# A change to a kernel

A Trainium2 kernel in raw Bass. Each change is traced through the code before it is run; then its result is given, and at the end why.

## The inputs

From the reference program:

~~~python
kernel_name = 'mk_cond_seq_d2_seqx_r4_692fa3'
~~~

The reference program's inputs, by name, type and shape:

~~~text
x: float32 [16, 256, 256]
cond_1024: float32 [16, 256]
mask_BxS_bk1: bool [16, 256]
L0_cond_g1: float32 [256]
L0_cond_g2: float32 [256]
L0_cond_w_qkv: float32 [256, 768]
L0_cond_b_qkv: float32 [768]
L0_cond_w_ao: float32 [256, 256]
L0_cond_b_ao: float32 [256]
L0_cond_w_fc: float32 [256, 2048]
L0_cond_b_fc: float32 [2048]
L0_cond_w_fo: float32 [1024, 256]
L0_cond_b_fo: float32 [256]
L0_cond_w_t1: float32 [256, 512]
L0_cond_b_t1: float32 [512]
L0_cond_w_t2: float32 [256, 1024]
L0_cond_b_t2: float32 [1024]
L1_cond_qkv_w: float32 [768, 256]
L1_cond_qkv_b: float32 [768]
L1_cond_proj_w: float32 [256, 256]
L1_cond_proj_b: float32 [256]
L1_cond_fc1_w: float32 [1024, 256]
L1_cond_fc1_b: float32 [1024]
L1_cond_fc2_w: float32 [256, 1024]
L1_cond_fc2_b: float32 [256]
L1_cond_ada_w: float32 [1536, 256]
L1_cond_ada_b: float32 [1536]
~~~

## The kernel

This version passes the check below. Parts that the changes do not touch are left out, as marked.

~~~python
from contextlib import ExitStack
import numpy as np
import concourse.bass as bass
from concourse import mybir
F32 = mybir.dt.float32
F16 = mybir.dt.float16
U8 = mybir.dt.uint8
ALU = mybir.AluOpType
ACT = mybir.ActivationFunctionType
AX = mybir.AxisListType
P = 128
SEQS, TOK, D, HEADS = 16, 256, 256, 16
HD = D // HEADS
TT = TOK // P
KT = D // P
HID = 4 * D
HT = HID // P
PAIRS = HEADS // 2
ROWS = 64
PARTS = ROWS // HD
MAX_SLOT, MASK_SLOT = 3 * HD, 3 * HD + 2
MAX_UNIT = 64.0
MASK_UNIT = 63232.0
EPS = (float(np.finfo(np.float32).eps), 1e-6)
# ... lines 25 to 43 stand in the diff
        steps += [("hid", HT - 1)]
    else:
        n = HT // 2
        for m in range(n + 2):
# ... lines 48 to 87 stand in the diff
    with ctx:
        def sb(name, shape, dt=F32):
            return ctx.enter_context(nc.sbuf_tensor(name, shape, dt))
# ... lines 91 to 93 left out
        def sem(name):
            if name not in sems:
                sems[name] = ctx.enter_context(nc.semaphore(name))
            return sems[name]
        weights = {}
        chunks = []
        for name, kts, n in (("qkv0", KT, 3 * D), ("ao0", KT, D), ("fc0", KT, 2 * HID), ("fo0", HT, D),
                             ("qkv1", KT, 3 * D), ("ao1", KT, D), ("fc1", KT, HID), ("fo1", HT, D)):
            hi, lo = sb(f"w_{name}_hi", [P, kts, n], F16), sb(f"w_{name}_lo", [P, kts, n], F16)
            weights[name] = (hi, lo)
            src = a[name].rearrange("(k p) n -> p k n", p=P)
            step = max(1, 2048 // n)
# ... lines 106 to 112 stand in the diff
            return 0.5 if chunks[n][0] in ("fo0", "fo1") else 1.0
        def staged(n):
            k, c = chunks[n][2].shape[1:]
            return stage[n % STAGES][:, 0:k * c].rearrange("p (k n) -> p k n", k=k)
        id32, id16 = sb("id32", [P, P]), sb("id16", [P, P], F16)
        consts = sb("consts", [P, 4, TT])
        b_row = sb("b_row", [P, 8 * D])
        b_qkv = (b_row[:, 0:3 * D], b_row[:, 5 * D:8 * D])
# ... lines 121 to 128 left out
        probs = sb("probs", [P, PRING, KT, TOK])
# ... lines 130 to 132 left out
        w_t1 = flat_probs[:, KT * 6 * D:KT * 8 * D].rearrange("p (k n) -> p k n", k=KT)
        w_t2 = [r[:].rearrange("p t c -> p (t c)") for r in (rope_c, rope_s)]
        t1 = sb("t1", [P, 4, SEQS])
        t1_tanh, t1_act = sb("t1_tanh", [P, 2, SEQS]), sb("t1_act", [P, 2, SEQS])
# ... lines 137 to 154 stand in the diff
            rs[s] = sb(f"rs_{s}", [P, 7, TT])
            xn[s] = sb(f"xn_{s}", [P, TT, D])
# ... lines 157 to 176 stand in the diff
        pS = [bank("pS0"), bank("pS1")]
        pX = [bank("pX0"), bank("pX1")]
# ... lines 179 to 184 stand in the diff
            return ap.rearrange("p a b -> p (a b)")
        def over_tiles(ap):
            return ap.unsqueeze(1).to_broadcast([P, TT, ap.shape[-1]])
        class Chain:
            def __init__(self, eng, name, before=0):
                self.eng, self.sem, self.n = eng, sem(name), before
            def link(self, ins):
                ins.then_inc(self.sem, 1)
# ... lines 193 to 200 stand in the diff
            with eng.Fori(2, SEQS - 1) as i:
                for step in iteration(i):
                    do(*step)
            for i in range(SEQS - 1, SEQS + 2):
                for step in iteration(i):
                    do(*step)
        def not_first(s):
            return not (type(s) is int and s == 0)
        def not_last(s):
            return not (type(s) is int and s == SEQS - 1)
# ... lines 211 to 214 left out
        def _(sp):
            sp.dma_start(cond[:], a["cond"].rearrange("(k p) s -> p k s", p=P)).then_inc(sem("cond_in"), 16)
            sp.dma_start(b_col[:], a["b_col"]).then_inc(sem("cols_in"), 16)
            sp.dma_start(w_t1, a["t1"].rearrange("(k p) n -> p k n", p=P)).then_inc(sem("t1_in"), 16)
# ... lines 219 to 225 stand in the diff
                sp.dma_start(staged(n), chunks[n][1]).then_inc(sem(f"stage{n}_in"), 16)
            sp.dma_start(b_row[:], a["b_row"]).then_inc(sem("rows_in"), 16)
            sp.dma_start(rope[:], a["rope"].rearrange("(t p) c -> p t c", p=P)).then_inc(sem("rope_in"), 16)
            def load_mod(stream, layer, s):
# ... lines 230 to 242 stand in the diff
            sp.dma_start(gates_dram, gates[:]).then_inc(sem("gates_out"), 16)
            sp.wait_ge(sem("mods_out"), 16)
            sp.wait_ge(sem("gates_out"), 16)
# ... lines 246 to 265 stand in the diff
        def _(pool):
            start = Chain(pool, "pool_start")
            start.link(pool.memset(id32[:], 0.0))
            start.link(pool.affine_select(out=id32[:], in_=id32[:], compare_op=ALU.not_equal, fill=1.0, base=0,
# ... lines 270 to 272 left out
            pool.tensor_copy(id16[:], id32[:]).then_inc(sem("ids_made"), 1)
            def rstd(s, layer, seq, job):
# ... lines 275 to 284 left out
                c.link(pool.tensor_tensor(r[:, 4], r[:, 3], r[:, 3], ALU.mult))
                c.link(pool.tensor_tensor(r[:, 5], r[:, 4], r[:, 2], ALU.mult))
                c.link(pool.tensor_tensor(r[:, 4], r[:, 5], consts[:, 0], ALU.mult))
# ... lines 288 to 302 stand in the diff
                    pool.wait_ge(sem("rope_in"), 16)
                for t in range(TT):
# ... lines 305 to 307 left out
                    pool.tensor_tensor(rope_c[:, t].rearrange("p (h c) -> p h c", c=HD), x, cos,
                                       ALU.mult).then_inc(sem("a0_rope"), 1)
                    xp = qk32[:, t].rearrange("p (h i two) -> p h i two", i=HD // 2, two=2)
                    sp_ = rope_s[:, t].rearrange("p (h i two) -> p h i two", i=HD // 2, two=2)
                    for e in range(2):
                        sin = rope[:, t, HD + 8 * e:HD + 8 * e + 8].unsqueeze(1).to_broadcast(
                            [P, 2 * HEADS, HD // 2])
                        pool.tensor_tensor(sp_[:, :, :, e], xp[:, :, :, 1 - e], sin,
                                           ALU.mult).then_inc(sem("a0_rope"), 1)
# ... lines 317 to 326 left out
        def _(act):
# ... lines 328 to 331 left out
            def split_weights(n):
                act.wait_ge(sem(f"stage{n % STAGES}_in"), 16 * (n // STAGES + 1))
                act.activation(chunks[n][2], staged(n), ACT.Copy, scale=halving(n)).then_inc(sem("w_hi"), 1)
            for n in range(last_chunk["ao0"]):
                split_weights(n)
            def modulate(s, layer, seq, job):
                act.wait_ge(sem(f"{s}_turned"), job + 1)
                act.wait_ge(sem(f"mod_{s}{layer}_in"), 16 * (seq + 1))
                m = mod[s, layer]
# ... lines 341 to 368 stand in the diff
                    if h >= PRING:
# ... lines 370 to 383 stand in the diff
                    act.wait_ge(sem("f0_fc"), HT * s + m + 1)
                    if m >= 2:
                        act.wait_ge(sem("f0_hid_lo"), HT * s + m - 1)
                    act.activation(act_work[:, m % 2, 0], pF[m % 2][:, TOK:2 * TOK], ACT.Tanh, scale=0.5,
                                   bias=half_bg[:, m:m + 1]).then_inc(sem("f0_gate"), 1)
                    act.activation(act_work[:, m % 2, 1], pF[m % 2][:, TOK:2 * TOK], ACT.Identity,
                                   bias=b_col[:, HT + m:HT + m + 1]).then_inc(sem("f0_gate"), 1)
                elif stream == "f" and kind == "fc":
# ... lines 392 to 395 left out
                    for j in range(2):
                        act.activation(xs1[:, m % 2, j], pF[m % 2][:, j * TOK:(j + 1) * TOK], ACT.Identity,
                                       bias=b_col[:, 16 + 2 * m + j:17 + 2 * m + j]).then_inc(sem("f1_xs"), 1)
# ... lines 399 to 405 left out
            walk(act, do)
        @block.vector
# ... lines 408 to 417 stand in the diff
            dve.tensor_tensor(cond_silu[:], cond_silu[:], cond[:], ALU.mult).then_inc(sem("cond_silu"), 1)
            dve.wait_ge(sem("cols_in"), 16)
            dve.tensor_scalar(half_bg[:], b_col[:, HT:2 * HT], 0.5, None, ALU.mult).then_inc(sem("half_bg"), 1)
            dve.wait_ge(sem("t1_mm"), 1)
            for m in range(4):
                dve.tensor_scalar(t1[:, m], pS[0][:, m * SEQS:(m + 1) * SEQS], b_col[:, 24 + m:25 + m], None,
                                  ALU.add).then_inc(sem("t1_made"), 1)
# ... lines 425 to 428 left out
            dve.tensor_tensor(t1_act[:], t1_act[:], t1[:, 0:2], ALU.mult).then_inc(sem("t1_act"), 1)
            dve.wait_ge(sem("t2_mm"), 1)
            for m in range(8):
                dve.tensor_scalar(tp[:, m], pS[1][:, m * SEQS:(m + 1) * SEQS], b_col[:, 28 + m:29 + m], None,
                                  ALU.add).then_inc(sem("tp_made"), 1)
            dve.wait_ge(sem("ada_mm"), 1)
            for m in range(12):
                dve.tensor_scalar(ada[:, m], pX[0][:, m * SEQS:(m + 1) * SEQS], b_col[:, 36 + m:37 + m], None,
                                  ALU.add).then_inc(sem("ada_made"), 1)
# ... lines 438 to 440 left out
            for k in range(KT):
                for st in range(2):
# ... lines 443 to 445 left out
                    c.link(dve.tensor_copy(mods[:, :, 4 * st + 2 + k], tp[:, 4 * st + k]))
                    c.link(dve.tensor_scalar(mods[:, :, 8 + 4 * st + k], ada[:, 6 * st + 2 + k], 1.0, None,
                                             ALU.add))
# ... lines 449 to 460 stand in the diff
                    ins.then_inc(sem("gates_made"), 1)
            def split_weights(n):
                dve.wait_ge(sem("w_hi"), n + 1)
                dve.scalar_tensor_tensor(out=chunks[n][3], in0=staged(n), scalar=halving(n), in1=chunks[n][2],
                                         op0=ALU.mult, op1=ALU.subtract).then_inc(sem("w_split"), 1)
# ... lines 466 to 468 left out
            def stats(s, layer, seq, job):
                x = source[s, layer]
                if (s, layer) == ("a", 0):
                    dve.wait_ge(sem("x_in"), 16 * (seq + 1))
# ... lines 473 to 479 stand in the diff
                dve.memset(settled[:], 0.0)
                for t in range(TT):
                    dve.bn_aggr(mv[s][:, t], bn6[s][:, t]).then_inc(sem(f"{s}_moments"), 1)
            def norm(s, layer, seq, job):
                dve.wait_ge(sem(f"{s}_moments"), TT * (job + 1))
                dve.wait_ge(sem(f"{s}_rstd"), job + 1)
                for t in range(TT):
                    r = rs[s][:, 6, t:t + 1]
                    if layer == 0:
                        ins = dve.tensor_scalar(xn[s][:, t], source[s, layer][:, t], r, None, ALU.mult)
                    else:
                        ins = dve.tensor_scalar(xn[s][:, t], source[s, layer][:, t], mv[s][:, t, 0:1], r,
                                                ALU.subtract, ALU.mult)
                    ins.then_inc(sem(f"{s}_xn"), 1)
            def split(s, job):
                dve.wait_ge(sem(f"{s}_h32"), KT * (job + 1))
                dve.tensor_copy(hhi[s][:], h32[s][:]).then_inc(sem(f"{s}_hhi"), 1)
# ... lines 497 to 524 stand in the diff
                elif kind == "norm":
                    norm(stream, layer, s, job)
                elif kind == "split":
# ... lines 528 to 534 stand in the diff
                else:
# ... lines 536 to 551 stand in the diff
                            dve.wait_ge(sem("a0_rope"), 3 * TT * s + 3 * (t + 1))
                            ins = dve.tensor_tensor(qkr[:, t], rope_c[:, t], rope_s[:, t], ALU.add)
                        else:
                            dve.wait_ge(sem("a_qk"), TT * job + t + 1)
                            dve.wait_ge(sem("valid_in"), 16 * (s + 1))
# ... lines 557 to 563 stand in the diff
                        dve.memset(qs, 0.0).then_inc(sem("a_slots"), 1)
                        dve.memset(ks, 0.0).then_inc(sem("a_slots"), 1)
                    else:
                        v = valid[:].unsqueeze(2).to_broadcast([P, TT, HEADS])
                        dve.tensor_scalar(qs, v, MASK_UNIT, None, ALU.mult).then_inc(sem("a_slots"), 1)
                        dve.tensor_scalar(ks, v, MASK_UNIT, -MASK_UNIT, ALU.mult, ALU.add).then_inc(
                            sem("a_slots"), 1)
                    for t in range(TT):
                        dve.wait_ge(sem("a_qkr"), TT * job + t + 1)
                        both = []
                        for rows, c0, again, lo in ((q_rows, 0, 2, 1), (k_rows, D, 1, 2)):
# ... lines 575 to 577 left out
                            dve.tensor_copy(part[:, :, 0:again + 1:again],
                                            x.unsqueeze(2).to_broadcast([P, HEADS, 2, HD])).then_inc(
# ... lines 580 to 584 left out
                elif kind == "score":
                    _, t, p = step
# ... lines 587 to 590 left out
                elif kind == "max":
# ... lines 592 to 596 left out
                    dve.tensor_scalar(hi, m, 1 / MAX_UNIT, None, ALU.mult).then_inc(sem("a_max_hi"), 1)
                    dve.wait_ge(sem("a_max_hi"), TT * job + t + 1)
# ... lines 599 to 617 stand in the diff
                if kind != "hid":
                    return
# ... lines 620 to 623 left out
                dve.scalar_tensor_tensor(out=work[:, 0], in0=work[:, 0], scalar=1.0, in1=work[:, 1], op0=ALU.add,
                                         op1=ALU.mult).then_inc(sem("f0_silu"), 1)
                dve.wait_ge(sem("f0_silu"), n)
                dve.scalar_tensor_tensor(out=work[:, 0], in0=pF[m % 2][:, 0:TOK], scalar=b_col[:, m:m + 1],
                                         in1=work[:, 0], op0=ALU.add, op1=ALU.mult).then_inc(sem("f0_hid"), 1)
# ... lines 629 to 655 left out
        def _(pe):
            def small(dst, w, x, n, arrived, signal):
                pe.wait_ge(sem(arrived), 16 * (KT if arrived == "t2_in" else 1))
                for m in range(n):
                    for k in range(KT):
                        ins = pe.matmul(dst[:, m * SEQS:(m + 1) * SEQS], w[k][:, m * P:(m + 1) * P], x[:, k],
                                        start=(k == 0), stop=(k == KT - 1))
                ins.then_inc(sem(signal), 1)
# ... lines 664 to 671 left out
            for st in range(2):
                for k in range(KT):
                    ins = pe.transpose(pX[1][0:SEQS, D * st + P * k:D * st + P * (k + 1)],
                                       ada[:, 6 * st + 4 + k], id32[:])
            ins.then_inc(sem("gates_mm"), 1)
# ... lines 677 to 683 stand in the diff
                        ins = pe.transpose(turned[s][:, k * TOK + t * P:k * TOK + (t + 1) * P],
                                           xn[s][:, t, k * P:(k + 1) * P], id32[:])
                ins.then_inc(sem(f"{s}_turned"), 1)
            def three(dst, terms):
                todo = [(l, r) for lh, ll, rh, rl in terms for l, r in ((lh, rh), (lh, rl), (ll, rh))]
                for n, (l, r) in enumerate(todo):
                    ins = pe.matmul(dst, l, r, start=(n == 0), stop=(n == len(todo) - 1))
                return ins
            def weights_ready(name, s):
                if static_start(s):
                    pe.wait_ge(sem("w_split"), last_chunk[name])
            def by_tokens(dst, hi, lo, w, t, cols, kts=KT):
                wh, wl = weights[w]
                tok = slice(t * P, (t + 1) * P)
                return three(dst, [(hi[:, k, tok], lo[:, k, tok], wh[:, k, cols], wl[:, k, cols])
                                   for k in range(kts)])
            def by_features(dst, s, w, m):
                wh, wl = weights[w]
# ... lines 702 to 708 stand in the diff
                ins.then_inc(sem("a_rows_turned"), 1)
            def do(stream, step, layer, s, job):
                kind = step if type(step) in (str, int) else step[0]
                if stream == "w":
                    return
                if kind == "norm":
                    turn_normed(stream, job)
                elif kind == "qkv":
                    weights_ready(f"qkv{layer}", s)
# ... lines 718 to 741 stand in the diff
                    pe.wait_ge(sem("a_max_slots"), TT * job + t + 1)
                    turn_rows(q_rows, t, 4 + t)
                elif kind == "exp":
# ... lines 745 to 756 stand in the diff
                    g = step[1]
                    pe.wait_ge(sem("a_exp"), HEADS * job + 4 * g + 4)
                    if g == 2:
                        pe.wait_ge(sem("a_oT"), 2 * job + 1)
                    for k in range(KT):
# ... lines 762 to 790 stand in the diff
                    if m == 0:
                        weights_ready(f"fc{layer}", s)
                        pe.wait_ge(sem("f_h"), job + 1)
                    if layer == 0:
# ... lines 795 to 797 left out
                        by_features(pF[m % 2][:, TOK:2 * TOK], "f", "fc0", HT + m).then_inc(sem("f0_fc"), 1)
                    else:
# ... lines 800 to 802 left out
                        by_features(pF[m % 2][:, TOK:2 * TOK], "f", "fc1", 2 * m + 1).then_inc(sem("f1_fc"), 1)
# ... lines 804 to 809 left out
                              HT).then_inc(sem("f_fo"), 1)
# ... lines 811 to 816 left out
def kernel(**inputs):
# ... lines 818 to 820 left out
    def rows(n, *names):
        row = np.concatenate([v[k] for k in names])
        return np.broadcast_to(row, (n, row.size))
    def cols(*names):
# ... lines 825 to 850 left out
~~~

## The check

Each version is built for the chip and then run in the instruction-level simulator with its race detector on. The run must end, and the outputs must be finite and agree with the reference within bounds. A version can fail by a data race, a semaphore race, a deadlock, NaN or inf, wrong values, a read of memory that it has not written, or a refusal by the build. The simulator fills memory that was never written with NaN and refuses most reads of bytes that still belong to an earlier tile.

## Change 1, to the kernel above

~~~diff
--- before.py
+++ after.py
@@ -25,19 +25,25 @@
 SCALE = HD ** -0.5
 GELU_C, GELU_A = float(np.sqrt(2.0 / np.pi)), 0.044715
 PRING = 8
-def attention_steps():
-    steps = ["stats", "norm", "split", "qkv", "rot", "slots", "turn"]
-    for t in range(TT):
-        steps += [("score", t, p) for p in range(PAIRS)] + [("max", t)]
+def spread(steps, begin, end):
+    return [(begin + (end - begin) * n / max(1, len(steps) - 1), s) for n, s in enumerate(steps)]
+def front_steps():
+    steps = [(0.0, "stats"), (0.07, "norm"), (0.12, "split"), (0.16, "qkv"), (0.22, "rot"), (0.27, "slots"),
+             (0.32, "turn")]
+    steps += spread([("score", 0, p) for p in range(PAIRS)] + [("max", 0)], 0.38, 0.67)
+    return steps + spread([("score", 1, p) for p in range(PAIRS)] + [("max", 1)], 0.68, 0.97)
+def back_steps():
+    steps = []
     for h in range(HEADS):
         steps.append(("exp", h))
         if h % 4 == 1 and h > 4:
             steps.append(("values", h // 4 - 1))
         if h == 10:
-            steps.append(("heads", 0))
-    return steps + [("values", 3), ("heads", 1), "on", "on_turn", "proj", "res"]
+            steps.append(("evict", 0))
+    steps = spread(steps + [("values", 3), ("evict", 1)], 0.0, 0.7)
+    return steps + [(0.74, "heads"), (0.78, "on"), (0.83, "on_turn"), (0.9, "proj"), (0.96, "res")]
 def ffn_steps(layer):
-    steps = ["stats", "norm", "split"]
+    steps = []
     if layer == 0:
         for m in range(HT):
             steps += [("fc", m)] + ([("hid", m - 1)] if m else [])
@@ -48,40 +54,29 @@
             steps += [("fc", m)] if m < n else []
             steps += [("arg", m - 1)] if 1 <= m <= n else []
             steps += [("hid", m - 2)] if m >= 2 else []
-    return steps + [("fo", 0), ("fo", 1), "res"]
-def merged(attention, ffn):
-    if not attention or not ffn:
-        return [("a", s) for s in attention] + [("f", s) for s in ffn]
-    out, k = [], 0
-    for n, s in enumerate(attention):
-        out.append(("a", s))
-        while k < len(ffn) and (k + 1) * len(attention) <= (n + 1) * len(ffn):
-            out.append(("f", ffn[k]))
-            k += 1
-    return out + [("f", s) for s in ffn[k:]]
+    steps = [(0.01, "stats"), (0.08, "norm"), (0.13, "split")] + spread(steps, 0.18, 0.84)
+    return steps + [(0.87, ("fo", 0)), (0.93, ("fo", 1)), (0.98, "res")]
 def job0(s):
     return 0 if type(s) is int and s == 0 else s * 2 - 1
 def job1(s):
     return 2 * SEQS - 1 if type(s) is int and s == SEQS - 1 else s * 2 + 2
-def iteration(i, first_weights=()):
+def iteration(u, first_weights=()):
     out = []
-    full = type(i) is not int
-    a0 = full or i < SEQS
-    f1 = full or 2 <= i
-    a1 = full or 1 <= i <= SEQS
-    f0 = full or i < SEQS
-    for slot, (has_a, la, sa, ja, has_f, lf, sf, jf) in enumerate((
-        (a0, 0, i, job0, f1, 1, i - 2, job1),
-        (a1, 1, i - 1, job1, f0, 0, i, job0),
+    for slot, jobs in enumerate((
+        (("b", 1, u - 2), ("a", 0, u), ("f", 0, u - 1)),
+        (("b", 0, u), ("a", 1, u - 1), ("f", 1, u - 2)),
     )):
-        steps = merged(attention_steps() if has_a else [], ffn_steps(lf) if has_f else [])
-        todo = list(first_weights[slot]) if first_weights else []
-        for n, (stream, step) in enumerate(steps):
-            if todo and n % 3 == 1:
-                out.append(("w", todo.pop(0), 0, 0, 0))
-            layer, s, j = (la, sa, ja) if stream == "a" else (lf, sf, jf)
-            out.append((stream, step, layer, s, j(s)))
-        out += [("w", k, 0, 0, 0) for k in todo]
+        placed = []
+        for stream, layer, s in jobs:
+            if type(u) is int and not 0 <= s < SEQS:
+                continue
+            steps = {"a": front_steps, "b": back_steps}[stream]() if stream != "f" else ffn_steps(layer)
+            job = (job1 if layer else job0)(s)
+            placed += [(at, (stream, step, layer, s, job)) for at, step in steps]
+        if first_weights:
+            placed += spread([("w", k, 0, 0, 0) for k in first_weights[slot]], 0.05, 0.9)
+        placed.sort(key=lambda x: x[0])
+        out += [x for _, x in placed]
     return out
 def build(nc, a, out):
     ctx = ExitStack()
@@ -106,7 +101,7 @@
             for k in range(0, kts, step):
                 e = min(k + step, kts)
                 chunks.append((name, src[:, k:e, :], hi[:, k:e, :], lo[:, k:e, :]))
-        STAGES = 3
+        STAGES = 2
         stage = [sb(f"stage{n}", [P, 2048]) for n in range(STAGES)]
         last_chunk = {name: n + 1 for n, (name, *_) in enumerate(chunks)}
         def halving(n):
@@ -137,18 +132,18 @@
         tp = sb("tp", [P, 8, SEQS])
         ada = sb("ada", [P, 12, SEQS])
         mask8, mods = sb("mask8", [P, SEQS, TT], U8), sb("mods", [P, SEQS, 18])
-        gate_b = sb("gate_b", [SEQS, 2 * D])
+        gate_bias = sb("gate_bias", [SEQS, 2 * D])
         gates = sb("gates", [SEQS, 4 * D])
         mods_dram = nc.dram_tensor("mods_dram", (SEQS, P, 18), F32, kind="Internal").ap()
         gates_dram = nc.dram_tensor("gates_dram", (SEQS, 4 * D), F32, kind="Internal").ap()
         mod = {("a", 0): sb("mod_a0", [P, 4]), ("a", 1): sb("mod_a1", [P, 4]),
                ("f", 0): sb("mod_f0", [P, 4]), ("f", 1): sb("mod_f1", [P, 4])}
         valid = sb("valid", [P, TT])
-        gate = {"a": sb("gate_a", [P, 2, D]), "f": sb("gate_f", [P, 2, D])}
+        gate = {"b": sb("gate_b", [P, 2, D]), "f": sb("gate_f", [P, 2, D])}
         x0, x1, x2, x3, y = (sb(n, [P, TT, D]) for n in ("x0", "x1", "x2", "x3", "y"))
         source = {("a", 0): x0, ("f", 0): x1, ("a", 1): x2, ("f", 1): x3}
-        target = {("a", 0): x1, ("f", 0): x2, ("a", 1): x3, ("f", 1): y}
-        bn6, mv, rs, xn, h32, hhi, hlo, xb, gated = {}, {}, {}, {}, {}, {}, {}, {}, {}
+        target = {("b", 0): x1, ("f", 0): x2, ("b", 1): x3, ("f", 1): y}
+        bn6, mv, rs, xn, h32, hhi, hlo, xb = {}, {}, {}, {}, {}, {}, {}, {}
         for s in "af":
             bn6[s] = sb(f"bn6_{s}", [P, TT, 6])
             mv[s] = sb(f"mv_{s}", [P, TT, 2])
@@ -157,20 +152,25 @@
             h32[s] = sb(f"h32_{s}", [P, KT, TOK])
             hhi[s] = sb(f"hhi_{s}", [P, KT, TOK], F16)
             hlo[s] = sb(f"hlo_{s}", [P, KT, TOK], F16)
-            xb[s] = sb(f"xb_{s}", [P, TT, D])
-            gated[s] = xn[s]
+        for key in ("b", 0), ("b", 1), ("f", 0):
+            xb[key] = sb(f"xb_{key[0]}{key[1]}", [P, TT, D])
+        xb["f", 1] = xb["f", 0]
         settled = sb("settled", [P, 1])
         qk32 = sb("qk32", [P, TT, 2 * D])
         qkr = rope_c
         q_rows = sb("q_rows", [P, TT, HEADS, ROWS], F16)
         k_rows = sb("k_rows", [P, TT, HEADS, ROWS], F16)
-        qT = sb("qT", [P, PAIRS, TOK], F16)
-        kT = sb("kT", [P, PAIRS, 2, TOK], F16)
-        v_ones = sb("v_ones", [P, TT, HEADS, 2 * HD])
+        qT = [sb("qT", [P, PAIRS, TOK], F16)[:],
+              stage[1][:, 0:1024].bitcast(F16).rearrange("p (r t) -> p r t", r=PAIRS)]
+        kT = [sb("kT", [P, PAIRS, 2, TOK], F16)[:],
+              stage[0][:, :].bitcast(F16).rearrange("p (r e t) -> p r e t", r=PAIRS, e=2)]
+        v_ones = [sb("v_ones", [P, TT, HEADS, 2 * HD])[:],
+                  stage[1][:, 1024:2048].rearrange("p (t h c) -> p t h c", t=TT, h=HEADS)]
         neg_max = sb("neg_max", [P, TT, HEADS])
         oT = sb("oT", [P, 2, 2, TOK])
         den = sb("den", [P, TT, HEADS, 1])
         on = sb("on", [P, TT, D])
+        gated = {"b": on, "f": xn["f"]}
         ohi, olo = sb("ohi", [P, KT, TOK], F16), sb("olo", [P, KT, TOK], F16)
         xs1, act_work = sb("xs1", [P, 2, 2, TOK]), sb("act_work", [P, 2, 2, TOK])
         hid_hi, hid_lo = sb("hid_hi", [P, HT, TOK], F16), sb("hid_lo", [P, HT, TOK], F16)
@@ -179,6 +179,7 @@
         pV, pT = bank("pV"), bank("pT")
         pF = [bank("pF0"), bank("pF1")]
         turned = {"a": pT, "f": pF[0]}
+        rows_bank = [pS[0], pS[1], pT, pS[1], pT, pT]
         def tiles(ap, n=2):
             return ap.rearrange("p (t c) -> p t c", t=n)
         def flat(ap):
@@ -193,8 +194,8 @@
                 self.n = self.n + 1
                 self.eng.wait_ge(self.sem, self.n)
         def walk(eng, do, loop=True):
-            lw = [list(range(last_chunk["ao0"], last_chunk["fo0"])),
-                  list(range(last_chunk["fo0"], len(chunks)))]
+            lw = [list(range(last_chunk["ao0"], last_chunk["fc0"])),
+                  list(range(last_chunk["fc0"], len(chunks))) + ["end"]]
             for i in range(2):
                 for step in iteration(i, lw if i == 0 else ()):
                     do(*step)
@@ -219,7 +220,7 @@
             for k in range(KT):
                 sp.dma_start(w_t2[k], a["t2"][k * P:(k + 1) * P, :]).then_inc(sem("t2_in"), 16)
             sp.dma_start(mask8[:], a["mask"]).then_inc(sem("mask_in"), 16)
-            sp.dma_start(gate_b[:], a["gate_b"]).then_inc(sem("gate_b_in"), 16)
+            sp.dma_start(gate_bias[:], a["gate_b"]).then_inc(sem("gate_bias_in"), 16)
             sp.dma_start(w_ada, a["ada"].rearrange("(k p) n -> p k n", p=P)).then_inc(sem("ada_in"), 16)
             sp.dma_start(x0[:], a["x"][0].rearrange("(t p) d -> p t d", p=P)).then_inc(sem("x_in"), 16)
             for n in range(STAGES):
@@ -230,13 +231,13 @@
                 col = 8 * layer + (4 if stream == "f" else 0)
                 sp.dma_start(mod[stream, layer][:], mods_dram[s, :, col:col + 4]).then_inc(
                     sem(f"mod_{stream}{layer}_in"), 16)
-                if layer:
-                    c = 0 if stream == "a" else 2 * D
-                    sp.dma_start(gate[stream][:].rearrange("p g d -> p (g d)"),
-                                 gates_dram[s, c:c + 2 * D].partition_broadcast(P)).then_inc(
-                                     sem(f"gate_{stream}_in"), 16)
-                    if stream == "a":
-                        sp.dma_start(valid[:], mods_dram[s, :, 16:18]).then_inc(sem("valid_in"), 16)
+                if (stream, layer) == ("a", 1):
+                    sp.dma_start(valid[:], mods_dram[s, :, 16:18]).then_inc(sem("valid_in"), 16)
+            def load_gate(stream, s):
+                c = 0 if stream == "b" else 2 * D
+                sp.dma_start(gate[stream][:].rearrange("p g d -> p (g d)"),
+                             gates_dram[s, c:c + 2 * D].partition_broadcast(P)).then_inc(
+                                 sem(f"gate_{stream}_in"), 16)
             sp.wait_ge(sem("mods_made"), 1)
             sp.dma_start(mods_dram.rearrange("s p c -> p s c"), mods[:]).then_inc(sem("mods_out"), 16)
             sp.wait_ge(sem("gates_made"), 1)
@@ -246,20 +247,31 @@
             for stream in "af":
                 for layer in range(2):
                     load_mod(stream, layer, 0)
+            load_gate("b", 0)
+            load_gate("f", 0)
             for n in range(STAGES, len(chunks)):
                 sp.wait_ge(sem("w_split"), n - STAGES + 1)
                 sp.dma_start(staged(n), chunks[n][1]).then_inc(sem(f"stage{n % STAGES}_in"), 16)
             def do(stream, step, layer, s, job):
-                if step != "res":
-                    return
-                sp.wait_ge(sem(f"{stream}_done"), job + 1)
-                if (stream, layer) == ("f", 1):
-                    sp.dma_start(out[s].rearrange("(t p) d -> p t d", p=P), y[:]).then_inc(sem("y_out"), 16)
-                if not_last(s):
-                    if (stream, layer) == ("a", 0):
-                        sp.dma_start(x0[:], a["x"][s + 1].rearrange("(t p) d -> p t d", p=P)).then_inc(
-                            sem("x_in"), 16)
-                    load_mod(stream, layer, s + 1)
+                if (stream, step) == ("a", ("max", 1)):
+                    if not_last(s):
+                        sp.wait_ge(sem("a_qT"), 4 * (job + 1))
+                        load_mod("a", layer, s + 1)
+                        if layer == 0:
+                            sp.wait_ge(sem("a0_xb"), s + 1)
+                            sp.dma_start(x0[:], a["x"][s + 1].rearrange("(t p) d -> p t d", p=P)).then_inc(
+                                sem("x_in"), 16)
+                elif step == "res":
+                    if (stream, layer) == ("b", 0) or (stream == "b" and not not_last(s)):
+                        return
+                    sp.wait_ge(sem(f"{stream}_done"), job + 1)
+                    if (stream, layer) == ("f", 1):
+                        sp.dma_start(out[s].rearrange("(t p) d -> p t d", p=P), y[:]).then_inc(sem("y_out"), 16)
+                    if not_last(s):
+                        if stream == "f":
+                            load_mod("f", layer, s + 1)
+                        if layer:
+                            load_gate(stream, s + 1)
             walk(sp, do)
             sp.wait_ge(sem("y_out"), 16 * SEQS)
         @block.gpsimd
@@ -288,15 +300,19 @@
                 c.link(pool.tensor_tensor(r[:, 5], r[:, 4], consts[:, 3], ALU.add))
                 pool.tensor_tensor(r[:, 6], r[:, 3], r[:, 5], ALU.mult).then_inc(sem(f"{s}_rstd"), 1)
             def with_bias(s, layer, seq, job):
-                pool.wait_ge(sem(f"{s}_done"), job)
+                to = "b" if s == "a" else "f"
+                if s == "f":
+                    pool.wait_ge(sem("f_done"), job)
+                elif not_first(seq):
+                    pool.wait_ge(sem("b_done"), (job1 if layer else job0)(seq - 1) + 1)
                 if layer == 0:
                     if static_start(seq):
                         pool.wait_ge(sem("rows_in"), 16)
                     bias = b_ao0 if s == "a" else b_fo0
                 else:
-                    pool.wait_ge(sem(f"gate_{s}_in"), 16 * (seq + 1))
-                    bias = gate[s][:, 1]
-                pool.tensor_tensor(xb[s][:], source[s, layer][:], over_tiles(bias), ALU.add).then_inc(
+                    pool.wait_ge(sem(f"gate_{to}_in"), 16 * (seq + 1))
+                    bias = gate[to][:, 1]
+                pool.tensor_tensor(xb[to, layer][:], source[s, layer][:], over_tiles(bias), ALU.add).then_inc(
                     sem(f"{s}{layer}_xb"), 1)
             def rotate(seq, job):
                 if static_start(seq):
@@ -341,28 +357,33 @@
                 for k in range(KT):
                     act.activation(h32[s][:, k], turned[s][:, k * TOK:(k + 1) * TOK], ACT.Identity,
                                    bias=m[:, 2 + k:3 + k], scale=m[:, k:k + 1]).then_inc(sem(f"{s}_h32"), 1)
-            def keep_turned(job, n):
+            def keep_turned(layer, job, n):
                 act.wait_ge(sem("a_rows_turned"), 6 * job + n + 1)
                 t = n % 2
-                src = (pT, pV)[t][:, :].bitcast(F16).rearrange("p (r c) -> p r c", r=PAIRS)
+                src = rows_bank[n][:, :].bitcast(F16).rearrange("p (r c) -> p r c", r=PAIRS)
                 cols = slice(t * P, (t + 1) * P)
                 if n < 2:
                     for e in range(2):
                         rows = slice(e * ROWS, (e + 1) * ROWS)
-                        act.activation(kT[rows, :, e, cols], src[rows], ACT.Copy).then_inc(sem("a_kT"), 1)
+                        act.activation(kT[layer][rows, :, e, cols], src[rows], ACT.Copy).then_inc(sem("a_kT"), 1)
                 else:
-                    act.activation(qT[:, :, cols], src, ACT.Copy).then_inc(sem("a_qT"), 1)
+                    act.activation(qT[layer][:, :, cols], src, ACT.Copy).then_inc(sem("a_qT"), 1)
             def do(stream, step, layer, s, job):
                 kind = step if type(step) is str or type(step) is int else step[0]
                 if stream == "w":
-                    split_weights(step)
+                    if step != "end":
+                        split_weights(step)
                 elif kind == "norm":
                     modulate(stream, layer, s, job)
                 elif kind == "turn":
+                    if not_first(s):
+                        act.wait_ge(sem("b_done"), (job1 if layer else job0)(s - 1) + 1)
+                    elif layer:
+                        act.wait_ge(sem("stages_over"), 2)
                     for n in range(4):
-                        keep_turned(job, n)
+                        keep_turned(layer, job, n)
                 elif kind == "max":
-                    keep_turned(job, 4 + step[1])
+                    keep_turned(layer, job, 4 + step[1])
                 elif kind == "exp":
                     h = step[1]
                     act.wait_ge(sem("a_scoresT"), HEADS * job + h + 1)
@@ -370,14 +391,14 @@
                         act.wait_ge(sem("a_values"), 4 * job + h // 4 - 1)
                     act.activation(probs[:, h % PRING].rearrange("p k t -> p (k t)"), pX[h % 2][:, :], ACT.Exp,
                                    scale=SCALE).then_inc(sem("a_exp"), 1)
-                elif kind == "heads":
+                elif kind == "evict":
                     g = step[1]
                     act.wait_ge(sem("a_values"), 4 * job + 2 * g + 2)
                     act.activation(oT[:, g].rearrange("p q t -> p (q t)"), pV[:, :], ACT.Copy).then_inc(
                         sem("a_oT"), 1)
                 elif kind == "on_turn":
                     act.wait_ge(sem("a_on_turned"), job + 1)
-                    act.activation(ohi[:].rearrange("p k t -> p (k t)"), pT[:, :], ACT.Copy).then_inc(
+                    act.activation(ohi[:].rearrange("p k t -> p (k t)"), pV[:, :], ACT.Copy).then_inc(
                         sem("a_ohi"), 1)
                 elif stream == "f" and kind == "fc" and layer == 0:
                     m = step[1]
@@ -408,10 +429,10 @@
         def _(dve):
             dve.memset(q_rows[:], 0.0).then_inc(sem("rows_made"), 1)
             dve.memset(k_rows[:], 0.0).then_inc(sem("rows_made"), 1)
-            dve.memset(kT[:], 0.0).then_inc(sem("rows_made"), 1)
+            dve.memset(kT[0], 0.0).then_inc(sem("rows_made"), 1)
             dve.wait_ge(sem("rows_made"), 3)
             dve.memset(k_rows[:, :, :, MAX_SLOT:MAX_SLOT + 2], MAX_UNIT).then_inc(sem("rows_made"), 1)
-            dve.memset(v_ones[:], 1.0).then_inc(sem("ones_made"), 1)
+            dve.memset(v_ones[0], 1.0).then_inc(sem("ones_made"), 1)
             c = Chain(dve, "mod_part")
             dve.wait_ge(sem("cond_tanh"), 1)
             c.link(dve.tensor_scalar(cond_silu[:], cond_tanh[:], 0.5, 0.5, ALU.mult, ALU.add))
@@ -449,12 +470,12 @@
                     c.link(dve.tensor_copy(mods[:, :, 10 + 4 * st + k], ada[:, 6 * st + k]))
             dve.tensor_copy(mods[:, :, 16:18], mask8[:]).then_inc(sem("mods_made"), 1)
             dve.wait_ge(sem("gates_mm"), 1)
-            dve.wait_ge(sem("gate_b_in"), 16)
+            dve.wait_ge(sem("gate_bias_in"), 16)
             for st in range(2):
                 c.link(dve.tensor_copy(gates[:, 2 * D * st:2 * D * st + D], pX[1][0:SEQS, D * st:D * st + D]))
                 ins = dve.tensor_tensor(gates[:, 2 * D * st + D:2 * D * (st + 1)],
                                         gates[:, 2 * D * st:2 * D * st + D],
-                                        gate_b[:, D * st:D * st + D], ALU.mult)
+                                        gate_bias[:, D * st:D * st + D], ALU.mult)
                 if st == 0:
                     c.link(ins)
                 else:
@@ -473,7 +494,7 @@
                 elif s == "a":
                     dve.wait_ge(sem("f_done"), job0(seq) + 1)
                 else:
-                    dve.wait_ge(sem("a_done"), (job1 if layer else job0)(seq) + 1)
+                    dve.wait_ge(sem("b_done"), (job1 if layer else job0)(seq) + 1)
                 for t in range(TT):
                     dve.bn_stats(bn6[s][:, t], x[:, t]).then_inc(sem(f"{s}_bn"), 1)
                 dve.wait_ge(sem(f"{s}_bn"), TT * (job + 1))
@@ -497,28 +518,28 @@
                 dve.wait_ge(sem(f"{s}_hhi"), job + 1)
                 dve.tensor_tensor(hlo[s][:], h32[s][:], hhi[s][:], ALU.subtract).then_inc(sem(f"{s}_h"), 1)
             def residual(s, layer, seq, job):
-                bank_ = pV if s == "a" else pF[0]
-                if s == "a":
-                    dve.wait_ge(sem("a_proj"), job + 1)
-                else:
-                    dve.wait_ge(sem("f_fo"), TT * (job + 1))
-                dve.wait_ge(sem(f"{s}{layer}_xb"), seq + 1)
+                dve.wait_ge(sem("a_proj"), job + 1) if s == "b" else dve.wait_ge(sem("f_fo"), TT * (job + 1))
+                dve.wait_ge(sem(f"{'a' if s == 'b' else 'f'}{layer}_xb"), seq + 1)
                 if (s, layer) == ("f", 1):
                     if not_first(seq):
                         dve.wait_ge(sem("y_out"), 16 * seq)
                 elif not_first(seq):
-                    dve.wait_ge(sem({("a", 0): "f0_xb", ("f", 0): "a1_xb", ("a", 1): "f1_xb"}[s, layer]), seq)
-                total = tiles(bank_[:, :])
+                    dve.wait_ge(sem({("b", 0): "f0_xb", ("f", 0): "a1_xb", ("b", 1): "f1_xb"}[s, layer]), seq)
+                total = tiles((pX[0] if s == "b" else pF[0])[:, :])
                 if layer:
                     dve.tensor_tensor(gated[s][:], total, over_tiles(gate[s][:, 0]), ALU.mult).then_inc(
                         sem(f"{s}1_gated"), 1)
                     dve.wait_ge(sem(f"{s}1_gated"), seq + 1)
                     total = gated[s][:]
-                dve.tensor_tensor(target[s, layer][:], total, xb[s][:], ALU.add).then_inc(
+                dve.tensor_tensor(target[s, layer][:], total, xb[s, layer][:], ALU.add).then_inc(
                     sem(f"{s}_done"), 1)
             def do(stream, step, layer, s, job):
                 kind = step if type(step) in (str, int) else step[0]
-                if stream == "w":
+                if step == "end":
+                    dve.wait_ge(sem("w_split"), len(chunks))
+                    dve.memset(kT[1], 0.0).then_inc(sem("stages_over"), 1)
+                    dve.memset(v_ones[1], 1.0).then_inc(sem("stages_over"), 1)
+                elif stream == "w":
                     split_weights(step)
                 elif kind == "stats":
                     stats(stream, layer, s, job)
@@ -528,7 +549,7 @@
                     split(stream, job)
                 elif kind == "res":
                     residual(stream, layer, s, job)
-                elif stream == "a":
+                elif stream in "ab":
                     attention(kind, step, layer, s, job)
                 elif layer == 0:
                     ffn0(kind, step, s)
@@ -536,16 +557,20 @@
                     ffn1(kind, step, s)
             def attention(kind, step, layer, s, job):
                 if kind == "qkv":
-                    if type(s) is int and s == 0:
+                    if not_first(s):
+                        dve.wait_ge(sem("b_done"), (job1 if layer else job0)(s - 1) + 1)
+                    else:
                         dve.wait_ge(sem("ones_made"), 1)
+                        if layer:
+                            dve.wait_ge(sem("stages_over"), 2)
                     for t in range(TT):
                         dve.wait_ge(sem("a_qkv"), TT * job + t + 1)
                         dve.tensor_tensor(qk32[:, t], pS[t][:, :], b_qkv[layer][:, 0:2 * D], ALU.add).then_inc(
                             sem("a_qk"), 1)
-                        dve.tensor_tensor(v_ones[:, t, :, 0:HD],
-                                          pX[t][:, 0:D].rearrange("p (h c) -> p h c", c=HD),
-                                          b_qkv[layer][:, 2 * D:3 * D].rearrange("p (h c) -> p h c", c=HD),
-                                          ALU.add).then_inc(sem("a_v"), 1)
+                    dve.tensor_tensor(v_ones[layer][:, :, :, 0:HD],
+                                      pT[:, :].rearrange("p (t h c) -> p t h c", t=TT, c=HD),
+                                      over_tiles(b_qkv[layer][:, 2 * D:3 * D]).rearrange(
+                                          "p t (h c) -> p t h c", c=HD), ALU.add).then_inc(sem("a_v"), 1)
                 elif kind == "rot":
                     for t in range(TT):
                         if layer == 0:
@@ -557,7 +582,7 @@
                             ins = dve.tensor_scalar(qkr[:, t], qk32[:, t], valid[:, t:t + 1], None, ALU.mult)
                         ins.then_inc(sem("a_qkr"), 1)
                 elif kind == "slots":
-                    dve.wait_ge(sem("a_v"), TT * (job + 1))
+                    dve.wait_ge(sem("a_v"), job + 1)
                     qs, ks = q_rows[:, :, :, MASK_SLOT], k_rows[:, :, :, MASK_SLOT]
                     dve.memset(q_rows[:, :, :, MAX_SLOT:MAX_SLOT + 2], 0.0).then_inc(sem("a_slots"), 1)
                     if layer == 0:
@@ -599,19 +624,19 @@
                     dve.scalar_tensor_tensor(out=lo, in0=m, scalar=1 / MAX_UNIT, in1=hi, op0=ALU.mult,
                                              op1=ALU.subtract).then_inc(sem("a_max_slots"), 1)
                 elif kind == "on":
-                    dve.wait_ge(sem("a_heads"), 2 * job + 2)
+                    dve.wait_ge(sem("a_heads"), job + 1)
                     for t in range(TT):
-                        o = pS[t][:, :].rearrange("p (h c) -> p h c", c=2 * HD)
+                        o = pX[t][:, :].rearrange("p (h c) -> p h c", c=2 * HD)
                         dve.reciprocal(den[:, t], o[:, :, HD:HD + 1]).then_inc(sem("a_den"), 1)
                     for t in range(TT):
-                        o = pS[t][:, :].rearrange("p (h c) -> p h c", c=2 * HD)
+                        o = pX[t][:, :].rearrange("p (h c) -> p h c", c=2 * HD)
                         dve.wait_ge(sem("a_den"), TT * job + t + 1)
                         dve.tensor_tensor(on[:, t].rearrange("p (h c) -> p h c", c=HD), o[:, :, 0:HD],
                                           den[:, t].to_broadcast([P, HEADS, HD]), ALU.mult).then_inc(
                                               sem("a_on"), 1)
                 elif kind == "on_turn":
                     dve.wait_ge(sem("a_ohi"), job + 1)
-                    dve.tensor_tensor(olo[:].rearrange("p k t -> p (k t)"), pT[:, :],
+                    dve.tensor_tensor(olo[:].rearrange("p k t -> p (k t)"), pV[:, :],
                                       ohi[:].rearrange("p k t -> p (k t)"), ALU.subtract).then_inc(
                                           sem("a_o"), 1)
             def ffn0(kind, step, s):
@@ -677,7 +702,7 @@
             pe.wait_ge(sem("gates_made"), 1)
             pe.wait_ge(sem("rows_made"), 4)
             def turn_normed(s, job):
-                pe.wait_ge(sem(f"{s}_done"), job)
+                pe.wait_ge(sem("a_qT"), 4 * job) if s == "a" else pe.wait_ge(sem("f_done"), job)
                 for t in range(TT):
                     pe.wait_ge(sem(f"{s}_xn"), TT * job + t + 1)
                     for k in range(KT):
@@ -702,7 +727,7 @@
                 c = slice(m * P, (m + 1) * P)
                 return three(dst, [(wh[:, k, c], wl[:, k, c], hhi[s][:, k], hlo[s][:, k]) for k in range(KT)])
             def turn_rows(rows, t, n):
-                dst = (pT, pV)[t][:, :].bitcast(F16)
+                dst = rows_bank[n][:, :].bitcast(F16)
                 for p in range(PAIRS):
                     ins = pe.transpose(dst[:, p * P:(p + 1) * P],
                                        rows[:, t, 2 * p:2 * p + 2].rearrange("p h c -> p (h c)"), id16[:])
@@ -718,24 +743,26 @@
                     pe.wait_ge(sem("a_h"), job + 1)
                     for t in range(TT):
                         by_tokens(pS[t][:, :], hhi["a"], hlo["a"], f"qkv{layer}", t, slice(0, 2 * D))
-                        by_tokens(pX[t][:, 0:D], hhi["a"], hlo["a"], f"qkv{layer}", t,
+                        by_tokens(pT[:, t * D:(t + 1) * D], hhi["a"], hlo["a"], f"qkv{layer}", t,
                                   slice(2 * D, 3 * D)).then_inc(sem("a_qkv"), 1)
                 elif kind == "turn":
                     pe.wait_ge(sem("a_slots"), 3 * (job + 1))
                     for t in range(TT):
                         pe.wait_ge(sem("a_rows"), 4 * job + 2 * (t + 1))
                         turn_rows(k_rows, t, t)
-                    for t in range(TT):
-                        pe.wait_ge(sem("a_kT"), 4 * job + 2 * (t + 1))
-                        turn_rows(q_rows, t, 2 + t)
+                    pe.wait_ge(sem("a_v"), job + 1)
+                    turn_rows(q_rows, 0, 2)
+                    pe.wait_ge(sem("a_kT"), 4 * (job + 1))
+                    turn_rows(q_rows, 1, 3)
                 elif kind == "score":
                     _, t, p = step
                     n = t * PAIRS + p
-                    pe.wait_ge(sem("a_qT"), 4 * job + t + 1)
+                    if n == 0:
+                        pe.wait_ge(sem("a_qT"), 4 * job + 2)
                     if n >= 2:
                         pe.wait_ge(sem("a_max"), 16 * job + n - 1)
-                    pe.matmul(pS[p % 2][:, :], qT[:, p, t * P:(t + 1) * P],
-                              kT[:, p].rearrange("p e t -> p (e t)"), start=True, stop=True).then_inc(
+                    pe.matmul(pS[p % 2][:, :], qT[layer][:, p, t * P:(t + 1) * P],
+                              kT[layer][:, p].rearrange("p e t -> p (e t)"), start=True, stop=True).then_inc(
                                   sem("a_scores"), 1)
                 elif kind == "max":
                     t = step[1]
@@ -745,12 +772,13 @@
                     h = step[1]
                     if h == 0:
                         pe.wait_ge(sem("a_qT"), 4 * job + 4)
-                        pe.wait_ge(sem("a_v"), TT * (job + 1))
+                        pe.wait_ge(sem("a_v"), job + 1)
+                        pe.wait_ge(sem("b_done"), job)
                     if h >= 2:
                         pe.wait_ge(sem("a_exp"), HEADS * job + h - 1)
                     for k in range(KT):
                         ins = pe.matmul(pX[h % 2][:, k * TOK:(k + 1) * TOK],
-                                        kT[:, h // 2, h % 2, k * P:(k + 1) * P], qT[:, h // 2],
+                                        kT[layer][:, h // 2, h % 2, k * P:(k + 1) * P], qT[layer][:, h // 2],
                                         start=True, stop=True)
                     ins.then_inc(sem("a_scoresT"), 1)
                 elif kind == "values":
@@ -762,29 +790,30 @@
                         for j in range(4):
                             h = 4 * g + j
                             ins = pe.matmul(pV[32 * j:32 * j + 32, (g % 2) * TOK:(g % 2 + 1) * TOK],
-                                            v_ones[:, k, h], probs[:, h % PRING, k],
+                                            v_ones[layer][:, k, h], probs[:, h % PRING, k],
                                             start=(k == 0), stop=(k == KT - 1))
                     ins.then_inc(sem("a_values"), 1)
                 elif kind == "heads":
-                    g = step[1]
-                    pe.wait_ge(sem("a_oT"), 2 * job + g + 1)
-                    for q in range(2):
-                        for t in range(TT):
-                            c = (2 * g + q) * P
-                            ins = pe.transpose(pS[t][:, c:c + P], oT[:, g, q, t * P:(t + 1) * P], id32[:])
+                    pe.wait_ge(sem("a_exp"), HEADS * (job + 1))
+                    for g in range(2):
+                        pe.wait_ge(sem("a_oT"), 2 * job + g + 1)
+                        for q in range(2):
+                            for t in range(TT):
+                                c = (2 * g + q) * P
+                                ins = pe.transpose(pX[t][:, c:c + P], oT[:, g, q, t * P:(t + 1) * P], id32[:])
                     ins.then_inc(sem("a_heads"), 1)
                 elif kind == "on_turn":
                     for t in range(TT):
                         pe.wait_ge(sem("a_on"), TT * job + t + 1)
                         for k in range(KT):
-                            ins = pe.transpose(pT[:, k * TOK + t * P:k * TOK + (t + 1) * P],
+                            ins = pe.transpose(pV[:, k * TOK + t * P:k * TOK + (t + 1) * P],
                                                on[:, t, k * P:(k + 1) * P], id32[:])
                     ins.then_inc(sem("a_on_turned"), 1)
                 elif kind == "proj":
                     weights_ready(f"ao{layer}", s)
                     pe.wait_ge(sem("a_o"), job + 1)
                     for t in range(TT):
-                        ins = by_tokens(pV[:, t * D:(t + 1) * D], ohi, olo, f"ao{layer}", t, slice(0, D))
+                        ins = by_tokens(pX[0][:, t * D:(t + 1) * D], ohi, olo, f"ao{layer}", t, slice(0, D))
                     ins.then_inc(sem("a_proj"), 1)
                 elif kind == "fc":
                     m = step[1]
~~~

### Trace

1. Hunks, in order.
- Step lists: attention splits into `front_steps` (stream a) and `back_steps` (stream b). `iteration(u)` sorts a, b, f and w steps by time.
- `STAGES` goes 3 to 2.
- `gate_b` buffer becomes `gate_bias`. `gate`, `target` and `xb` get b keys, and `gated["b"]` is `on`.
- `qT`, `kT`, `v_ones` become per-layer pairs; layer 1 lies in `stage`.
- `rows_bank` is added; `walk` re-divides the weight chunks and adds "end".
- SP: `load_gate`, and new reload points.
- Pool: `with_bias` waits.
- ACT: `turn`, `evict`, `on_turn` from `pV`.
- DVE: memsets, `stages_over`, `b_done`, one `a_v` per job, `on` from `pX`, residual from `pX[0]`.
- PE: v into `pT`, rows through `rows_bank`, heads into `pX`, `on_turn` into `pV`, proj into `pX[0]`.

2. Job numbers. The a stream runs a0(0)=job 0 at u=0, a0(1)=1 and a1(0)=2 at u=1, a0(2)=3 and a1(1)=4 at u=2, and ends with a1(15)=31 at u=16. The b stream runs b0(0)=0, b0(1)=1, b1(0)=2, b0(2)=3, and b1(15)=31 at u=17. The f stream runs f0(0)=0 at u=1, then f0(1)=1 and f1(0)=2 at u=2. Each stream's jobs rise by one in program order, so counters such as `b_done` match. In the Fori, i=2 gives s=i-2=0 as an expression; `not_first` is true and the waits become `f1_xb >= 0` and `y_out >= 0`, which are harmless.

3. Stages. The chunks are qkv0 1, ao0 1, fc0 2, fo0 1, qkv1 1, ao1 1, fc1 1, fo1 1: nine. SP loads n=2..8 after `w_split >= n-1`, and ACT waits `16 * (n // 2 + 1)`. SP enters `walk` only after n=8 is issued, which needs `w_split >= 7`. Those splits lie in u=0, whose a0(0) and b0(0) need only loads issued before. No cycle.

4. Is the stage memory free when layer 1 takes it? "end" (u=0, slot 1, 0.9, last of six) waits `w_split >= 9`. Each split waited `w_hi`, so DMA writes, ACT reads and DVE reads of both stages are finished. Then `kT[1]` and `v_ones[1]` are memset. a1(0) at u=1 waits `stages_over >= 2` on DVE in `qkv` and on ACT in `turn`, before any write to `qT[1]` or `kT[1]`. Sizes per partition: kT 8*2*256 fp16 = 8192 bytes, all of stage 0; qT 4096 bytes and v_ones 2*16*32 fp32 = 4096 bytes, the halves of stage 1. The zero blocks and ones columns come from those memsets. Total space falls: one stage (8 KiB) goes, one xb (2 KiB) comes.

5. Layer reuse. a0(s) waits `b_done` of b0(s-1), in the preceding slot; a1(s) waits that of b1(s-1), slot 0 of the same u. At i=2, `job0(i-1)+1` = 2 and `job1(i-2)+1` = 3, matching b0(1)=1 and b1(0)=2. Both DVE `qkv` and ACT `turn` carry the wait, so PE reads of `qT`, `kT`, `v_ones` by back steps are over. `xb["b", layer]` has the same wait in `with_bias`. `ao1` at b1(0) is now in the Fori, and `static_start` is left out. Does b1(0) read weights unguarded? PE's score for a1 followed ACT's `stages_over` wait, and that follows `w_split >= 9`, so the order exists either way.

6. Front banks. `turned["a"]` is `pT`; PE waits `a_qT >= 4*job`, so the last row eviction of job-1 is over. `qkv` waits `a_h`, after ACT's reads, and then writes v to both halves of `pT`, one closed group after the other. DVE reads both after `a_qkv` 2*job+2, and `a_v` is 1 per job in every visible wait. The add's operands are [P,2,16,16], with one PSUM input.
`turn`: k rows to `pS[0]` and `pS[1]` after `a_rows`, which follows DVE's qk reads; q row 0 to `pT` after `a_v`; q row 1 to `pS[1]` after `a_kT >= 4(job+1)`. Scores start after `a_qT >= 4*job+2`; then each from n = 2 on waits `a_max`, n-1.

7. Rows 4 and 5 both use `pT` in `rows_bank`. PE's max step has only `a_max_slots` before `turn_rows(q_rows, t, 4 + t)`. Can PE overwrite `pT` while ACT still copies row 4? A direct `a_qT` 4*job+3 wait is missing, so an indirect chain is needed.
With b present: ACT runs max 0 at 0.67, then evict 1 at 0.70. PE heads at 0.74 waits `a_oT` 2*job+2, before its max 1 at 0.97. The Trainium skill states that ACT's queue is strict FIFO, so evict 1's signal follows the row-4 copy.
Without b there are three slots.
- u=0, slot 0: weights at 0.05 and 0.9. DVE waits ACT's `w_hi` of chunk 3 at 0.9, then makes `a_max_slots` at 0.97. Ordered.
- u=1, slot 0: f0 has 16 steps over 0.18..0.84. fc 7 is at 0.752, where ACT makes `f0_gate`; DVE's hid 7 at 0.84 consumes `act_work` before max 1. Its wait is left out, but it is unchanged data flow.
- u=16, slot 1: f1 has 12 steps; arg 3 is at 0.72 and hid 3 at 0.84. The ACT tanh lines are left out; ACT's tanh for m=3 cannot precede 0.72, and DVE's hid consumes it before 0.97.
The chain holds in each slot on what is printed, with the last two resting on unseen unchanged waits.

8. Back banks. exp 0 waits `b_done >= job`, so `pX` is free of proj. Heads waits `a_exp` 16*(job+1), so ACT's `pX` reads are over; DVE's `on` waits the single `a_heads` job+1. `on_turn` writes `pV` after both `a_oT`. proj writes `pX[0]` after `a_o`, which follows DVE's `on` reads. The next job's values in `pV` follow that `a_o` wait. `on` as gated buffer is overwritten only after `a_proj`, past PE's transposes of it. Closed.

9. Probs ring and order in back. values 0 follows exp 5, and exp 8 needs `a_values` 4*job+1. values 1 follows exp 9; evict 0 follows exp 10; values 2 follows exp 13 and waits `a_oT` 2*job+1. Every wait of the back steps points backwards in the shared list, so there is no deadlock among them.

10. SP. At ("max", 1), `a_qT >= 4(job+1)` covers DVE's reads of x0 and `valid` and ACT's of `mod`; `a0_xb >= s+1` covers pool's read of x0. `gate["b"]` reloads after b1's `b_done`; the pool read by a1(s+1) in the next slot waits 16*(s+2). The preload of gates 0 gives the first 16. One DMA per semaphore is in flight at these points.

11. Residual targets: x1 written by b0(s) waits `f0_xb >= s`; x2 by f0(s) waits `a1_xb`; x3 by b1(s) waits `f1_xb`. DVE's own norm reads of the older sequence sit in an earlier slot in each case, and DVE's wait on `h32` in that job's `split` covers them, through PE's wait on `xn` and ACT's on `turned`. Pool's rotate into `rope_c` comes after this job's qk add by its data flow (its wait line is left out), and that add stands behind the earlier job's slot copies on DVE.

12. Weighing. No count, alias or bank failed. The riskiest new access is the row-5 transpose into `pT`, closed by PE's `a_oT` wait in heads where b runs and by DVE's waits on ACT elsewhere; the residual risk is a data race there. The forecast is a pass.

Verdict before the run: it passes the check (chance of passing: 77 in 100).

### Result

The version passed the check.

## Why change 1 passed

A near version failed with a data race:

~~~text
RaceCondition: Single-core race (core 0)
READ(gate_b) without proper synchronization with prior op WRITE(gate_b) that updates gate_b_in to 48, but this READ only waited on gate_b_in >= 32. The prior op is SDMA packets on HWDGE queue of SP (qSPDynamicHW) engines 0,1,2,3,4,5,6,7,8,9,10,11,12,13,14,15 (#36 on engine 0).
Prior Instruction I-125 :  SP DMACopy out=[dt.float32@gate_b_set:[[512, 128], [1, 512]], R64[SP_bcreg0_lo:SP_bcreg0_hi]] in=[dt.float32@gates_dram_set:R[SP_tmp_123][[0, 128], [1, 512]], R64[SP_bcreg0_lo:SP_bcreg0_hi]] queue=qSPDynamicHW mode=Copy oob_is_err=True cce_op=AluOpType.bypass single_packet=False ant_dge_precooked=True  update:S[gate_b_in]+=16
[cut]
~~~

From that version to this one:

~~~diff
--- before.py
+++ after.py
@@ -133,5 +133,5 @@
         ada = sb("ada", [P, 12, SEQS])
         mask8, mods = sb("mask8", [P, SEQS, TT], U8), sb("mods", [P, SEQS, 18])
-        gate_b = sb("gate_bias", [SEQS, 2 * D])
+        gate_bias = sb("gate_bias", [SEQS, 2 * D])
         gates = sb("gates", [SEQS, 4 * D])
         mods_dram = nc.dram_tensor("mods_dram", (SEQS, P, 18), F32, kind="Internal").ap()
@@ -221,5 +221,5 @@
                 sp.dma_start(w_t2[k], a["t2"][k * P:(k + 1) * P, :]).then_inc(sem("t2_in"), 16)
             sp.dma_start(mask8[:], a["mask"]).then_inc(sem("mask_in"), 16)
-            sp.dma_start(gate_b[:], a["gate_b"]).then_inc(sem("gate_b_in"), 16)
+            sp.dma_start(gate_bias[:], a["gate_b"]).then_inc(sem("gate_bias_in"), 16)
             sp.dma_start(w_ada, a["ada"].rearrange("(k p) n -> p k n", p=P)).then_inc(sem("ada_in"), 16)
             sp.dma_start(x0[:], a["x"][0].rearrange("(t p) d -> p t d", p=P)).then_inc(sem("x_in"), 16)
@@ -263,4 +263,6 @@
                                 sem("x_in"), 16)
                 elif step == "res":
+                    if (stream, layer) == ("b", 0) or (stream == "b" and not not_last(s)):
+                        return
                     sp.wait_ge(sem(f"{stream}_done"), job + 1)
                     if (stream, layer) == ("f", 1):
@@ -469,10 +471,10 @@
             dve.tensor_copy(mods[:, :, 16:18], mask8[:]).then_inc(sem("mods_made"), 1)
             dve.wait_ge(sem("gates_mm"), 1)
-            dve.wait_ge(sem("gate_b_in"), 16)
+            dve.wait_ge(sem("gate_bias_in"), 16)
             for st in range(2):
                 c.link(dve.tensor_copy(gates[:, 2 * D * st:2 * D * st + D], pX[1][0:SEQS, D * st:D * st + D]))
                 ins = dve.tensor_tensor(gates[:, 2 * D * st + D:2 * D * (st + 1)],
                                         gates[:, 2 * D * st:2 * D * st + D],
-                                        gate_b[:, D * st:D * st + D], ALU.mult)
+                                        gate_bias[:, D * st:D * st + D], ALU.mult)
                 if st == 0:
                     c.link(ins)
~~~

The change makes a new buffer named `gate_b`: `gate = {"b": sb("gate_b", [P, 2, D]), ...}`, reloaded by `load_gate`, which signals `sem(f"gate_{stream}_in")`, that is `gate_b_in`. The start-up bias load used the same semaphore name. Because `sem(name)` returns the one semaphore of that name, the two streams of DMAs would share a count.

In the near version the bias load adds 16 to `gate_b_in` and the first gate load brings it to 32. The reload for sequence 1 brings it to 48, while `with_bias` waits only `16 * (seq + 1)`, 32 at sequence 1. The message says exactly this: the write "updates gate_b_in to 48", the read "only waited on gate_b_in >= 32". With `sem("gate_bias_in")` the first gate load gives 16 and the reload 32, so the wait is met only by the load it needs. The rule comes from the message and the code's counts; the Trainium skill's page "DMA: Bandwidth & Descriptors" likewise asks for a dedicated semaphore.

The early return for b results is the other differing hunk; the message does not concern it. Without it, SP at layer 0 would only wait on `b_done`, and at the last sequence likewise.

On a chip. No chip run of this version is shown, and a pass in the simulator leaves that open.

The trace in hindsight. The forecast was right. Step 10 decided it: "the first 16" for the preload of gates 0 is true because the bias load signals `gate_bias_in`; the step did not name that rename as the reason, though step 1 noted the buffer's. Step 7's "u=0, slot 0: weights at 0.05 and 0.9" stands: `last_chunk["ao0"]` is 2 and `last_chunk["fc0"]` is 4 by step 3's own counts, so slot 0 holds chunks 2 and 3, and b0(0) runs in slot 1 only, so the absence of b is right too. Step 3 is false in one detail, "Those splits lie in u=0": `w_split >= 7` counts chunks 0 to 6, and ACT splits chunks 0 and 1 before `walk`, in `for n in range(last_chunk["ao0"])`; its conclusion of no cycle is not touched. Steps 7 and 11 lean on left-out lines, as they say. The pass settles the row-5 `pT` doubt for the simulator.

To carry over. When a change adds a buffer whose semaphore name is formed from a stream letter, check that no start-up DMA already signals that name, and recount the first wait from zero.
